# A change to a kernel

A Trainium2 kernel in raw Bass for eight cores. Each change is traced through the code before it is run; then its result is given, and at the end why.

## The inputs

From the reference program:

~~~python
kernel_name = 'mk_hybrid_d1_jaxref_1024_4c5985'
~~~

The reference program's inputs, by name, type and shape, before any split over the cores:

~~~text
L0_attn_a_x: float32 [8, 2048, 1024]
L0_attn_a_w_in: float32 [3072, 1024]
L0_attn_a_b_in: float32 [3072]
L0_attn_a_w_out: float32 [1024, 1024]
L0_attn_a_b_out: float32 [1024]
L0_attn_b_ln_g: float32 [1024]
L0_attn_b_ln_b: float32 [1024]
L0_attn_b_Wq: float32 [1024, 1024]
L0_attn_b_Wkv: float32 [1024, 128]
L0_attn_b_null_kv: float32 [2, 64]
L0_attn_b_null_attn_bias: float32 [16]
L0_attn_b_pb_w0: float32 [1, 1024]
L0_attn_b_pb_b0: float32 [1024]
L0_attn_b_pb_ln0_g: float32 [1024]
L0_attn_b_pb_ln0_b: float32 [1024]
L0_attn_b_pb_w1: float32 [1024, 1024]
L0_attn_b_pb_b1: float32 [1024]
L0_attn_b_pb_ln1_g: float32 [1024]
L0_attn_b_pb_ln1_b: float32 [1024]
L0_attn_b_pb_w2: float32 [1024, 16]
L0_attn_b_pb_b2: float32 [16]
L0_attn_b_Wo: float32 [1024, 1024]
L0_attn_b_out_ln_g: float32 [1024]
L0_attn_b_out_ln_b: float32 [1024]
L0_ffn_gate_W: float32 [1024, 8]
L0_ffn_W1: float32 [8, 1024, 512]
L0_ffn_b1: float32 [8, 512]
L0_ffn_W2: float32 [8, 512, 1024]
L0_ffn_b2: float32 [8, 1024]
L0_ffn_Ws1: float32 [1024, 512]
L0_ffn_bs1: float32 [512]
L0_ffn_Ws2: float32 [512, 1024]
L0_ffn_bs2: float32 [1024]
L0_ffn_route_scale: float32 []
~~~

## The kernel

This version passes the check below. Parts that the changes do not touch are left out, as marked.

~~~python
import contextlib
import numpy as np
import concourse.bass as bass
import concourse.mybir as mybir
from concourse.bass_utils import run_bass_kernel_spmd
F32 = mybir.dt.float32
BF16 = mybir.dt.bfloat16
AF = mybir.ActivationFunctionType
Alu = mybir.AluOpType
AX = mybir.AxisListType.X
NCORES = 8
L = 2048
D = 1024
NLT = 16
NHEAD = 16
DH = 64
# ... lines 17 to 22 stand in the diff
    nc = bass.Bass("TRN2", target_bir_lowering=False)
    def din(name, shape, dtype=F32):
        return nc.dram_tensor(name, shape, dtype, kind="ExternalInput").ap()
    X = din("x", [L, D])
# ... lines 27 to 29 left out
    BoutR = din("b_out_row", [1, D])
# ... lines 31 to 61 left out
    PbB2 = din("pb_b2c", [16, 1])
    PbW0T = din("pb_w0T", [128, 8])
    B0R = din("pb_b0_row", [1, D])
# ... lines 65 to 72 stand in the diff
    WinT_b = dscr("winT_b", [24, 128, 8, 128]).ap()
    WoutT_b = dscr("woutT_b", [8, 128, 1024]).ap()
    W1_b = dscr("w1_b", [8, 128, 4, 8, 128]).ap()
# ... lines 76 to 83 stand in the diff
    stack = contextlib.ExitStack()
    sm = {n: stack.enter_context(nc.semaphore(n)) for n in (
        "a_exp", "a_oproj", "a_pj", "a_pjm", "a_qk", "a_ratio", "a_recip",
# ... lines 87 to 89 left out
        "b_proj", "b_qev", "b_qk", "b_rb", "b_rec", "b_res",
        "b_rstd", "b_sumsq", "b_var", "b_vev", "b_vlog",
        "b_vmm", "b_vones", "b_vrev", "b_wscaled", "c_ones", "c_rs",
# ... lines 93 to 100 stand in the diff
        "ln_trans", "p_center", "p_l0", "p_l1",
        "p_l1_ev", "p_l2", "p_lnst",
        "p_act", "p_dve", "p_pe", "d_aw",
        "p_mask", "p_max", "p_mlog", "p_mrstd", "p_norm", "p_post",
        "p_silu0", "p_silu1", "p_sq", "p_stat", "p_tbl", "p_texp", "p_zero",
        "d_prow",
    )}
    for n in (
        "d_w1", "d_w2", "d_xs",
    ):
        sm[n] = [stack.enter_context(nc.semaphore(f"{n}{i}"))
                 for i in range(3)]
    for n in ("d_ys", "d_yg"):
        sm[n] = [stack.enter_context(nc.semaphore(f"{n}{i}"))
                 for i in range(4)]
    sm["d_x"] = [stack.enter_context(nc.semaphore(f"d_x{i}"))
                 for i in range(4)]
    sm["d_win"] = [stack.enter_context(nc.semaphore(f"d_win{i}"))
                   for i in range(6)]
    sm["d_eb"] = [stack.enter_context(nc.semaphore(f"d_eb{i}r"))
                  for i in range(4)]
    def sbuf(name, shape, dtype):
        return stack.enter_context(nc.sbuf_tensor(name, shape, dtype))
    stream = sbuf("stream", [128, NLT, 1024], F32)
    xnT = sbuf("xnT", [128, 8, 2048], BF16)
    arA = sbuf("arA", [128, 24576], BF16)
    arB = sbuf("arB", [128, 8192], BF16)
    arC = sbuf("arC", [128, 10240], BF16)
    arD = sbuf("arD", [128, 6144], BF16)
# ... lines 130 to 158 left out
        "p (a b) -> p a b", b=4)
    Sa = sbuf("Sa", [128, 2, 64], F32)
    Ra = sbuf("Ra", [128, 2, 64], F32)
# ... lines 162 to 172 stand in the diff
    psB = psB_h.ap()
    psA_bf = psA_h.ap().bitcast(BF16)
    psB_bf = psB_h.ap().bitcast(BF16)
    def cb(ar, off, shape):
        v = ar.ap()[:, off:off + int(np.prod(shape))]
        if len(shape) > 1:
            names = " ".join(f"d{i}" for i in range(len(shape)))
            v = v.rearrange(f"p ({names}) -> p {names}",
                            **{f"d{i}": s for i, s in enumerate(shape)})
        return v
    def cf(ar, off, shape):
        v = ar.ap().bitcast(F32)[:, off // 2:off // 2 + int(np.prod(shape))]
        if len(shape) > 1:
            names = " ".join(f"d{i}" for i in range(len(shape)))
            v = v.rearrange(f"p ({names}) -> p {names}",
                            **{f"d{i}": s for i, s in enumerate(shape)})
        return v
# ... lines 190 to 215 left out
    wring = cb(arC, 0, [6, 8, 128])
    esum = [cf(arC, 6144, [1024]), xn_tok.ap().rearrange(
        "p a c -> p (a c)").bitcast(F32)]
    escr = cb(arD, 0, [1024])
    RhT = cb(arD, 1024, [2, 128])[0:32, :, :]
    hsel = cb(arD, 1280, [16, 128])[0:32, :, :]
    boutR = cb(arD, 3328, [1024])[0:1, :]
    xtok = cb(arA, 0, [16, 1024])
    hsh = cb(arA, 16384, [2, 4, 512])
    ws1 = cb(arB, 0, [4, 8, 128])
# ... lines 226 to 232 stand in the diff
    ysb = cf(arA, 16384, [4, 1024])
    yg = [cf(arD, 0, [1024]), cf(arD, 2048, [1024]), cf(arD, 4096, [1024]),
          cf(arC, 6144, [1024])]
    xnTf = xnT.ap().rearrange("p a c -> p (a c)")
    w1r = [arC.ap()[:, 0:4096], xnTf[:, 0:4096], xnTf[:, 4096:8192]]
    w2r = [arC.ap()[:, 4096:8192], xnTf[:, 8192:12288], xnTf[:, 12288:16384]]
# ... lines 239 to 244 stand in the diff
    rs16 = [cf(arD, 5376 + 32 * i, [16]) for i in range(8)]
    rs8 = [cf(arD, 5632 + 16 * i, [8]) for i in range(3)]
    rcmp8 = cf(arD, 5680, [8, 8])
    rte = cf(arD, 5808, [NTILE])
# ... lines 249 to 254 stand in the diff
    ywork = cf(arD, 0, [1024])
    optT = xnT
    wq = cb(arB, 0, [8, 1024])
    wores = cb(arB, 0, [8, 1024])
    wkk = cb(arC, 0, [8, 128])
    wv = cb(arC, 1024, [8, 64])
    outg_b = cb(arC, 0, [1024])
    outb_b = cb(arC, 1024, [1024])
    kT = cb(arC, 2048, [2048])
    vA = cb(arC, 4096, [16, 128])
    ering = cb(arC, 6144, [3, 2, 512])
# ... lines 266 to 337 left out
    FFN_LN = (1, 3)
    def slot_loads(f, j):
        return f * ((NTILE - j % 3 + 2) // 3) + j // 3 + 1
    def ys_loads(f, i, q=0):
        return f * ((2 * NTILE - i + 3) // 4) + q // 4
    def ln_stats(v, st, lt):
        pa, g = lt % 2, (st - 1) * 16 + lt
        v.bn_stats(bnst[:, 2 * pa, :], stream[:, lt, 0:512])
        v.bn_stats(bnst[:, 2 * pa + 1, :],
                   stream[:, lt, 512:1024]).then_inc(sm["ln_stats"], 1)
# ... lines 348 to 351 left out
    def ln_rstd(a, st, lt):
        pa, g = lt % 2, (st - 1) * 16 + lt
        a.wait_ge(sm["ln_aggr"], g + 1)
        if g >= 2:
            a.wait_ge(sm["ln_norm"], g + 15)
        a.activation(lnscr[:, 4 * pa + 2:4 * pa + 3],
                     lnscr[:, 4 * pa + 1:4 * pa + 2], AF.Ln,
                     bias=eps2b[:] if st == 2 else epsb[:],
                     scale=1.00001 if st == 2 else 1.0
                     ).then_inc(sm["ln_log"], 1)
        a.wait_ge(sm["ln_log"], g + 1)
        a.activation(lnscr[:, 4 * pa + 3:4 * pa + 4],
                     lnscr[:, 4 * pa + 2:4 * pa + 3], AF.Exp,
                     scale=-0.5).then_inc(sm["ln_rstd"], 1)
# ... lines 366 to 369 left out
    def ln_norm(v, st, lt):
        pa, g = lt % 2, (st - 1) * 16 + lt
        v.wait_ge(sm["ln_rstd"], g + 1)
        v.tensor_scalar(xrow(st, lt), stream[:, lt, :],
# ... lines 374 to 376 left out
                        ).then_inc(sm["ln_norm"], 1)
    def ln_transpose(t, st, lt):
        base = 2048 + (lt % 2) * 1024
        t.wait_ge(sm["ln_norm"], st * 16 + lt + 1)
# ... lines 381 to 393 left out
        for i, lt in enumerate(lts):
# ... lines 395 to 398 left out
    def sync_prog(e):
        for dst, src in [(w0T, PbW0T), (posc, PosC),
# ... lines 401 to 406 left out
                         (routef[:], RouteF)]:
            e.dma_start(dst, src).then_inc(sm["d_const"], 16)
        e.wait_ge(sm["p_zero"], 1)
        e.wait_ge(sm["p_dve"], 11)
        for r in range(3):
# ... lines 412 to 429 stand in the diff
            e.dma_start(ebv(g, 0, n),
                        bass.AP(TBLh, (g % 8) * 2 * TW,
# ... lines 432 to 465 stand in the diff
        e.wait_ge(sm["p_zero"], 1)
        for r, src in enumerate([PbW0, B0R, OnesR]):
            e.dma_start(wrow[32 * r:32 * r + 1, :], src
                        ).then_inc(sm["d_cast"], 16)
        for dst, src in [(pbw2[:], PbW2t),
                         (ident[:], Ident), (gatesb[:], GateW),
                         (lnbTb[:], LnB), (nkz, NulKZ), (vnul, VNulP),
                         (flip, Flip), (routeb[:], RouteB)]:
# ... lines 474 to 489 left out
    def gpsimd_attn_a(e):
        e.wait_ge(sm["p_tbl"], 4)
# ... lines 492 to 494 left out
        for j in range(24):
# ... lines 496 to 502 left out
            if j == 11:
                for d_, s_ in [(W1_b, W1t), (Ws1_b, Ws1t), (W2_b, W2t),
                               (Ws2_b, Ws2t)]:
                    e.dma_start(d_, s_).then_inc(sm["d_ffn_cast"], 16)
    def gpsimd_ffn(e, f):
        e.wait_ge(sm["a_res" if f == 0 else "b_res"], 32 if f == 0 else 16)
# ... lines 509 to 550 stand in the diff
                    ).then_inc(sm["d_wq"], 16)
        e.wait_ge(sm["f_w2"], 2 * NTILE)
        e.dma_start(wkk, Wkkt).then_inc(sm["d_wkv"], 16)
        e.dma_start(wv, Wvt).then_inc(sm["d_wkv"], 16)
    def gpsimd_attn_b(e):
# ... lines 556 to 560 left out
        e.dma_start(outg_b, OutLnG.broadcast_to([128, D])
# ... lines 562 to 589 left out
        for lt in range(12, 16):
# ... lines 591 to 596 left out
    def tensor_pos_l0(e, rc, fcs):
        if rc > 1:
            e.wait_ge(sm["p_tbl"], rc - 1)
# ... lines 600 to 643 left out
    def tensor_attn_a(e):
        def job(kind, p, i):
# ... lines 646 to 672 left out
            mm.then_inc(sm["a_pjm"], 1)
        e.wait_ge(sm["ln_copy"], 16)
        e.wait_ge(sm["p_tbl"], 4)
# ... lines 676 to 678 left out
        for v in range(256):
# ... lines 680 to 684 left out
            for mc in range(2):
                for h in range(2):
                    hs = slice(64 * h, 64 * h + 64)
                    mm = e.matmul(abank(2 * v + h)[:, ts(mc, 512)],
# ... lines 689 to 691 left out
                    if mc == 1:
                        mm.then_inc(sm["a_qk"], 1)
# ... lines 694 to 698 left out
        for lt in range(NLT):
            if lt % 4 == 0:
                e.wait_ge(sm["a_pj"], A_INDEX[("spread", 7, lt // 4)] + 1)
            for dc in range(2):
# ... lines 703 to 706 left out
                for pp in range(0 if lt >= 12 else 7, 8):
                    mm = e.matmul(ps, vT[:, pp, ts(lt)],
# ... lines 709 to 711 left out
                if lt >= 12:
                    mm = e.matmul(ps, ones1[:], boutR[0:1, ts(dc, 512)],
                                  start=False, stop=True)
                mm.then_inc(sm["a_oproj"], 1)
    def tensor_ffn(e, f):
        st = FFN_LN[f]
        def gate(lt):
            e.wait_ge(sm["ln_copy"], st * 16 + lt + 1)
            for k in range(8):
                mm = e.matmul(psB[:, ts(lt, 8)], xnT[:, k, ts(lt)],
                              gatesb[:, k, :], start=(k == 0), stop=(k == 7))
            mm.then_inc(sm["f_gl"], 1)
        def shared1(lc):
            for m in range(4):
                if lc > 0:
                    e.wait_ge(sm["f_sgelu"], f * 16 + lc * 4 - 3 + m)
                for k in range(8):
                    mm = e.matmul(psA[:, ts(m, 512)], ws1[:, m, k, :],
                                  xnT[:, k, ts(lc, 512)],
                                  start=(k == 0), stop=(k == 7))
                mm.then_inc(sm["f_sw1"], 1)
        def shared2(lc):
            e.wait_ge(sm["f_sgelu"], f * 16 + lc * 4 + 4)
            for lt in range(4 * lc, 4 * lc + 4):
                if lt >= 2:
                    e.wait_ge(sm["f_sres"], f * 16 + lt - 1)
                for dc in range(2):
# ... lines 739 to 742 left out
                                 ws2[:, hc, ts(dc, 512)],
                                 start=(hc == 0), stop=False)
                    mm = e.matmul(o, g_extT[:, ts(lt)], b2e[:, ts(dc, 512)],
# ... lines 746 to 752 stand in the diff
                o = 2048 + a * 1024
                for k in range(8):
                    mm = e.transpose(psA_bf[:, o + k * 128:o + k * 128 + 128],
                                     xs[:, j % 3, a, ts(k)], ident[:])
                mm.then_inc(sm["f_t"], 1)
        def first(j):
            e.wait_ge(sm["d_w1"][j % 3], slot_loads(f, j) * 16)
            e.wait_ge(sm["f_xt"], 2 * (f * NTILE + j) + 2)
            for m in range(4):
                if j >= 1:
                    e.wait_ge(sm["f_gelu"],
                              4 * (f * NTILE + j - 1) + (m | 1) + 1)
                for k in range(8):
                    o = m * 1024 + k * 128
                    mm = e.matmul(psA[:, ts(m, 256)],
                                  w1r[j % 3][:, o:o + 128], xT[:, j % 2, k, :],
                                  start=(k == 0), stop=(k == 7))
                mm.then_inc(sm["f_w1"], 1)
        def second(j):
            e.wait_ge(sm["d_w2"][j % 3], slot_loads(f, j) * 16)
            e.wait_ge(sm["f_gelu"], 4 * (f * NTILE + j) + 4)
            for a in range(2):
                if j >= 1:
                    e.wait_ge(sm["f_yev"], 2 * (f * NTILE + j - 1) + a + 1)
                for dc in range(2):
                    for hc in range(4):
                        o = hc * 1024 + dc * 512
                        mm = e.matmul(psB[:, a * 1024 + dc * 512:
# ... lines 781 to 784 left out
                mm.then_inc(sm["f_w2"], 1)
        for lt in range(NLT):
# ... lines 787 to 789 left out
        gate(NLT - 1)
        e.wait_ge(sm["d_ws"], (f + 1) * 32)
        shared1(0)
        e.wait_ge(sm["f_m"], f + 1)
# ... lines 794 to 796 left out
        e.matmul(psB[:, 256:384], before, mb, start=True, stop=False)
        e.matmul(psB[:, 256:384], totb, tbefore, start=False, stop=True)
# ... lines 799 to 811 stand in the diff
        for lc in range(2, 4):
            shared1(lc)
# ... lines 814 to 816 left out
        rows(0)
        for j in range(NTILE):
            if j + 1 < NTILE:
                rows(j + 1)
# ... lines 821 to 824 left out
    def tensor_bproj(e, c, i):
# ... lines 826 to 832 left out
        for k in range(8):
            w = wkk[:, k, :] if i == 0 else wq[:, k, ts(i - 1)]
            mm = e.matmul(psA[:, ts(n % 4, 512)], w, xnT[:, k, ts(c, 512)],
                          start=(k == 0), stop=(k == 7))
        mm.then_inc(sm["b_proj"], 1)
    def tensor_bvalues(e, c):
        if c >= 1:
            e.wait_ge(sm["b_vev"], c)
        for j in range(4):
            for k in range(8):
                mm = e.matmul(psB[:, ts(j, 64)], xnT[:, k, ts(4 * c + j)],
                              wv[:, k, :], start=(k == 0), stop=(k == 7))
        mm.then_inc(sm["b_vmm"], 1)
# ... lines 846 to 851 left out
    def tensor_attn_b(e):
        e.wait_ge(sm["f_yev"], 2 * NTILE)
# ... lines 854 to 860 left out
        for k in range(8):
            mm = e.matmul(psB[0:1, 64:128], lnbTb[:, k:k + 1], wv[:, k, :],
                          start=(k == 0), stop=(k == 7))
        mm.then_inc(sm["b_bias_mm"], 1)
# ... lines 865 to 867 left out
        for lt in range(4):
# ... lines 869 to 886 left out
        def scores(g, n, t):
# ... lines 888 to 901 left out
            mm.then_inc(sm["b_qk"], 1)
        def values(g, n, t, r):
# ... lines 904 to 919 left out
            mm.then_inc(sm["b_av"], 1)
# ... lines 921 to 929 left out
        for lt in range(NLT):
# ... lines 931 to 933 left out
            for i in range(8):
                for dc in range(2):
                    mm = e.matmul(ybank(lt)[:, ts(dc, 512)],
# ... lines 937 to 939 left out
            mm.then_inc(sm["b_oproj"], 1)
    def scalar_prog(e):
        for lt in range(NLT):
# ... lines 943 to 947 left out
        e.activation(rcol[:, 2, :], rcol[:, 3, :], AF.Ln, bias=epsb[:],
                     scale=1.0).then_inc(sm["p_act"], 1)
# ... lines 950 to 953 left out
        for rc in range(4):
# ... lines 955 to 963 left out
            if rc == 0:
                e.wait_ge(sm["p_lnst"], 17)
                e.activation(lnb[:, 0, :], lnmv[:, :, 1], AF.Ln, bias=epsb[:],
                             scale=1.0).then_inc(sm["p_act"], 1)
# ... lines 968 to 973 left out
            for lt in range(4 * rc, 4 * rc + 4):
                if lt >= 4:
                    e.wait_ge(sm["ln_trans"], lt - 3)
                e.activation(xrow(0, lt), stream[:, lt, :], AF.Identity,
                             bias=lnb[:, 2, lt:lt + 1],
                             scale=lnb[:, 1, lt:lt + 1]
                             ).then_inc(sm["ln_norm"], 1)
# ... lines 981 to 988 left out
            for fc in range(8):
                e.wait_ge(sm["p_norm"], rc * 8 + fc + 1)
                e.activation(xh1[:, rc % 2, fc, :], h0[:, fc, :], AF.Silu,
                             bias=pbc[:, 5, fc:fc + 1],
                             scale=pbc[:, 4, fc:fc + 1]
# ... lines 994 to 996 left out
        e.activation(tblsb[:, 127:2175], tbl32, AF.Exp, bias=tb16[:, 1:2],
                     scale=1.0).then_inc(sm["p_texp"], 1)
        scalar_attn_a(e)
# ... lines 1000 to 1005 stand in the diff
                     bias=pbb2c[0:16, :], scale=1.0).then_inc(sm["p_tbl"], 1)
    def scalar_pos_silu0(e, rc):
        if rc >= 2:
            e.wait_ge(sm["p_l2"], rc - 1)
        for fc in range(8):
            e.wait_ge(sm["p_l0"], rc * 8 + fc + 1)
            e.activation(xh1[:, rc % 2, fc, :], psA[:, ts(fc % 2, 512)],
                         AF.Silu, bias=pbc[:, 2, fc:fc + 1],
                         scale=pbc[:, 1, fc:fc + 1]
                         ).then_inc(sm["p_silu0"], 1)
    def scalar_attn_a(e):
        for u in range(512):
# ... lines 1018 to 1027 left out
            else:
                if v >= 2:
                    e.wait_ge(sm["a_red"], v - 1)
                e.activation(esum[v % 2], abank(u), AF.Exp, bias=-CSTAB,
                             scale=0.125).then_inc(sm["a_exp"], 1)
    def scalar_ffn(e, f):
        for lt in range(NLT):
            ln_rstd(e, FFN_LN[f], lt)
        e.wait_ge(sm["f_gl"], (f + 1) * 16)
        e.activation(rt[0].rearrange("p a b -> p (a b)"), psB[:, 0:128],
                     AF.Sigmoid).then_inc(sm["f_sig"], 1)
        for lc in range(4):
            for m in range(4):
                e.wait_ge(sm["f_sw1"], f * 16 + lc * 4 + m + 1)
                if lc >= 2:
                    e.wait_ge(sm["f_sw2"], f * 16 + (lc - 2) * 4 + 4)
                e.activation(hsh[:, lc % 2, m, :], psA[:, ts(m, 512)],
                             AF.Gelu, bias=bs1T[:, m:m + 1], scale=1.0
                             ).then_inc(sm["f_sgelu"], 1)
        e.wait_ge(sm["f_b1"], f + 1)
        for j in range(NTILE):
            for m in range(4):
                e.wait_ge(sm["f_w1"], 4 * (f * NTILE + j) + (m | 1) + 1)
# ... lines 1051 to 1057 stand in the diff
            ln_rstd(e, 2, lt)
        e.wait_ge(sm["b_bias_ev"], 1)
        for c in range(4):
            for i in range(1, 9):
# ... lines 1062 to 1065 left out
                e.activation(qT[:, i - 1, ts(c, 512)], psA[:, ts(n % 4, 512)],
                             AF.Identity, bias=bqk[:, i - 1:i], scale=1.0
# ... lines 1068 to 1080 left out
        for g in range(NGEN):
            p = g % 8
            for n, t, r in slots(g):
# ... lines 1084 to 1090 left out
                else:
# ... lines 1092 to 1094 left out
                    e.activation(ering[:, r % 3, :, a:512],
                                 sbank(n)[:, :, a:512], AF.Exp, bias=-CSTAB,
                                 scale=0.125).then_inc(sm["b_exp"], 1)
# ... lines 1098 to 1100 left out
        def rstd(lt):
            e.wait_ge(sm["b_var"], 2 * lt + 2)
            e.activation(onrm[:, lt, 3:4], onrm[:, lt, 2:3], AF.Ln,
                         bias=epsb[:], scale=1.0).then_inc(sm["b_vlog"], 1)
            e.wait_ge(sm["b_vlog"], lt + 1)
            e.activation(onrm[:, lt, 2:3], onrm[:, lt, 3:4], AF.Exp,
                         scale=-0.5).then_inc(sm["b_rstd"], 1)
        for lt in range(NLT):
# ... lines 1109 to 1111 left out
            e.activation(biased[:, 0:1024], ybank(lt), AF.Identity,
                         scale=1.0 / 1024.0, accum_out=onrm[:, lt, 0:1]
# ... lines 1114 to 1121 left out
        rstd(NLT - 1)
    def vector_prog(e):
        for t, val in [(ones1, 1.0), (onesc, 1.0), (cm8, -CSTAB),
# ... lines 1125 to 1131 stand in the diff
        e.tensor_copy(rs_b[:], psB[:, 0:1]).then_inc(sm["c_rs"], 1)
        b0T = pbc[:, 0, :]
        e.tensor_tensor(pco[:, 0, :], w0T, w0T, Alu.mult)
# ... lines 1135 to 1139 left out
        e.tensor_reduce(pcs[:, 0:5], pco, axis=AX, op=Alu.add
# ... lines 1141 to 1150 left out
        e.tensor_scalar(rcol[:, 1, :], posc, pc5[:, 0:1], pc5[:, 5:6],
                        op0=Alu.mult, op1=Alu.add).then_inc(sm["p_dve"], 1)
# ... lines 1153 to 1157 left out
        e.tensor_scalar(rcol[:, 1, :], rcol[:, 2, :], pc5[:, 2:3], None,
                        op0=Alu.add).then_inc(sm["p_dve"], 1)
        e.wait_ge(sm["p_dve"], 7)
        e.tensor_tensor(rcol[:, 3, :], rcol[:, 1, :], rcol[:, 5, :],
                        Alu.subtract).then_inc(sm["p_dve"], 1)
# ... lines 1163 to 1174 left out
        for lt in range(NLT):
# ... lines 1176 to 1188 left out
        e.wait_ge(sm["p_tbl"], 4)
# ... lines 1190 to 1195 left out
        e.tensor_scalar(tb16[:, 3:4], tb16[:, 2:3], tb16[:, 1:2], -CSTAB,
                        op0=Alu.add, op1=Alu.add).then_inc(sm["p_max"], 1)
# ... lines 1198 to 1203 left out
        for lt in range(NLT):
# ... lines 1205 to 1247 left out
    def vector_attn_a(e):
# ... lines 1249 to 1273 left out
        for v in range(256):
# ... lines 1275 to 1279 left out
            e.tensor_reduce(Sa[:, p % 2, col:col + 1], esum[v % 2],
                            axis=AX, op=Alu.add).then_inc(sm["a_red"], 1)
            if v % 32 == 31:
                sa, ra = Sa[:, p % 2, :], Ra[:, p % 2, :]
                e.wait_ge(sm["a_red"], v + 1)
                e.tensor_tensor(sa[:, 0:32], sa[:, 0:32], sa[:, 32:64],
                                Alu.add).then_inc(sm["a_sum"], 1)
# ... lines 1287 to 1294 left out
        for n in range(32):
            ps = (psA, psB)[n % 6 // 4][:, ts(n % 6 % 4, 512)]
            dst = stream[:, n // 2, ts(n % 2, 512)]
            e.wait_ge(sm["a_oproj"], n + 1)
            e.scalar_tensor_tensor(dst, ps, 1.0, dst, op0=Alu.mult,
                                   op1=Alu.add).then_inc(sm["a_res"], 1)
        e.wait_ge(sm["a_res"], 32)
    def vector_route(e, f):
# ... lines 1303 to 1309 stand in the diff
            e.wait_ge(sm["f_rt"], n[0])
        def over8(x):
            return x.unsqueeze(2).broadcast_to([128, 16, 8])
        def over16(x):
            return x.unsqueeze(1).broadcast_to([128, 16, 8])
        e.wait_ge(sm["f_sig"], f + 1)
        done(e.tensor_scalar(sc, sg, rs_b[:, 0:1], None, op0=Alu.mult))
        done(e.tensor_reduce(m1, sc, axis=AX, op=Alu.max))
        done(e.tensor_tensor(eq, sc, over8(m1), Alu.is_equal))
        done(e.tensor_tensor(cd, eq, over16(em8), Alu.mult))
        done(e.tensor_reduce(a1, cd, axis=AX, op=Alu.min))
# ... lines 1321 to 1323 left out
        done(e.tensor_reduce(m2, sc2, axis=AX, op=Alu.max))
        done(e.tensor_tensor(eq, sc2, over8(m2), Alu.is_equal))
        done(e.tensor_tensor(cd, eq, over16(em8), Alu.mult))
        done(e.tensor_reduce(a2, cd, axis=AX, op=Alu.min))
        done(e.tensor_tensor(oh2, over16(em8), over8(a2), Alu.is_equal))
        e.tensor_tensor(mb.rearrange("p (a b) -> p a b", a=16), oh1, oh2,
                        Alu.add).then_inc(sm["f_m"], 1)
        e.tensor_tensor(tot, m1, m2, Alu.add).then_inc(sm["f_gsum"], 1)
        e.wait_ge(sm["f_tot"], f + 1)
        e.tensor_copy(totb, psB[:, 128:256]).then_inc(sm["f_totb"], 1)
        e.wait_ge(sm["f_gsum"], f + 1)
        done(e.reciprocal(inv, tot))
        e.wait_ge(sm["f_rank"], f + 1)
        done(e.tensor_tensor(
            rcmp8, psB[:, 384:392].unsqueeze(2).broadcast_to([128, 8, 8]),
            bnd.unsqueeze(1).broadcast_to([128, 8, 8]), Alu.is_gt))
        done(e.tensor_reduce(nt, rcmp8, axis=AX, op=Alu.add))
        done(e.tensor_tensor(rcmp8, low, nt.unsqueeze(1)
                             .broadcast_to([128, 8, 8]), Alu.mult))
        done(e.tensor_reduce(base, rcmp8, axis=AX, op=Alu.add))
        e.tensor_tensor(incl, base, nt, Alu.add)
        done(e.scalar_tensor_tensor(
            pos, over16(base), 256.0,
            psB[:, 256:384].rearrange("p (a b) -> p a b", a=16),
            op0=Alu.mult, op1=Alu.add))
        e.tensor_tensor(eq, oh1, pos, Alu.mult)
# ... lines 1350 to 1358 stand in the diff
        done(e.tensor_tensor(eq, oh2, over8(gwt[:, 1, :]), Alu.mult))
# ... lines 1360 to 1375 stand in the diff
        done(e.tensor_tensor(
            rb1, roh.unsqueeze(2).broadcast_to([128, NTILE, 4, 8]),
            b1T[:].rearrange("p (e m) -> p m e", m=4).unsqueeze(1)
# ... lines 1379 to 1385 stand in the diff
        e.wait_ge(sm["f_gtr"], f + 1)
        e.tensor_copy(g_extT, psB_bf[0:9, 2048:4096]
                      ).then_inc(sm["f_gext"], 1)
        for lt in range(NLT):
            e.wait_ge(sm["f_sw2"], f * 16 + lt + 1)
            for dc in range(2):
                o = stream[:, lt, ts(dc, 512)]
# ... lines 1393 to 1397 left out
        def rows(j):
            for a in range(2):
                e.wait_ge(sm["f_t"], 2 * (f * NTILE + j) + a + 1)
                if j >= 2:
                    e.wait_ge(sm["f_w1"], 4 * (f * NTILE + j - 2) + 4)
                e.tensor_copy(xT[:, j % 2, :, ts(a)],
                              psA_bf[:, 2048 + a * 1024:3072 + a * 1024]
                              .rearrange("p (k c) -> p k c", k=8)
                              ).then_inc(sm["f_xt"], 1)
        def results(j):
            for a in range(2):
                q = 2 * j + a
                e.wait_ge(sm["f_w2"], 2 * (f * NTILE + j) + a + 1)
                if f * 4 + q >= 4:
                    e.wait_ge(sm["d_ys"][q % 4], ys_loads(f, q % 4, q) * 16)
                e.tensor_copy(ysb[:, q % 4, :],
                              psB[:, a * 1024:a * 1024 + 1024]
                              ).then_inc(sm["f_yev"], 1)
# ... lines 1416 to 1422 left out
    def vector_combine(e, f, lt):
        for c in range(2):
            i = 2 * lt + c
            e.wait_ge(sm["d_yg"][i % 4], (f * 8 + i // 4 + 1) * 16)
            if c == 1:
                e.wait_ge(sm["f_first"], f * 16 + lt + 1)
# ... lines 1429 to 1431 left out
            op.then_inc(sm["f_first" if c == 0 else "f_res"], 1)
    def vector_bkv(e, c, step):
        if step == 0:
            e.wait_ge(sm["b_proj"], c * 9 + 1)
            e.tensor_scalar(
# ... lines 1437 to 1439 left out
                bqk[:, 8:9], None, op0=Alu.add).then_inc(sm["b_kev"], 1)
# ... lines 1441 to 1443 left out
            e.tensor_tensor(vtmp,
                            psB[:, 0:256].rearrange("p (a d) -> p a d", a=4),
                            bass.AP(bvb, 0, [[64, 128], [0, 4], [1, 64]]),
                            Alu.add).then_inc(sm["b_vev"], 1)
# ... lines 1448 to 1452 left out
    def vector_attn_b(e):
        e.memset(vA[:, :, 64:128], 1.0).then_inc(sm["b_vones"], 1)
        vector_combine(e, 0, 0)
        e.wait_ge(sm["f_res"], 1)
# ... lines 1457 to 1467 left out
        for lt in range(NLT):
            ln_norm(e, 2, lt)
            if lt + 1 < NLT:
                vector_combine(e, 0, lt + 1)
                e.wait_ge(sm["f_res"], lt + 2)
# ... lines 1473 to 1530 left out
        for lt in range(NLT):
# ... lines 1532 to 1544 left out
            e.scalar_tensor_tensor(stream[:, lt, :], yw, onrm[:, lt, 2:3],
                                   stream[:, lt, :], op0=Alu.mult,
                                   op1=Alu.add).then_inc(sm["b_res"], 1)
# ... lines 1548 to 1555 left out
def _host_prep(inputs):
# ... lines 1557 to 1584 left out
        np.concatenate([b2, bs2.reshape(1, D)], axis=0))
# ... lines 1586 to 1594 left out
        np.concatenate([Wk, Wk], axis=1).reshape(8, 128, 128)
# ... lines 1596 to 1627 left out
    d["pos_col"] = np.ascontiguousarray(
        np.arange(L, dtype=f).reshape(16, 128).T)
    d["ones_row"] = np.ones((1, D), f)
    d["pb_b0_row"] = gi("L0_attn_b_pb_b0").reshape(1, D)
# ... lines 1632 to 1635 left out
        hs[1, qt, qt, 64:128] = 1.0
    d["headsel"] = np.ascontiguousarray(hs.reshape(32, 2048))
    i8, i128 = np.arange(8), np.arange(128)
# ... lines 1639 to 1652 stand in the diff
    shared = _host_prep(inputs)
    x = np.asarray(inputs["L0_attn_a_x"], np.float32)
    nc = build_nc()
    in_maps = []
    for core in range(NCORES):
# ... lines 1658 to 1661 left out
    return np.stack([res.results[c]["out"] for c in range(NCORES)], axis=0)
~~~

## The check

Each version is built for the chip and then run in the instruction-level simulator with its race detector on. The run must end, and the outputs must be finite and agree with the reference within bounds. A version can fail by a data race, a semaphore race, a deadlock, NaN or inf, wrong values, a read of memory that it has not written, or a refusal by the build. The simulator fills memory that was never written with NaN and refuses most reads of bytes that still belong to an earlier tile. The race detector takes semaphore waits and drains, with what follows from them, as order. Queue order serves between TensorE's matmuls and transposes, except in the row-tile case below; on another engine it does not order a compute instruction's write after an earlier compute instruction's read, whatever the distance. It also counts as data races, when nothing orders them, two engines on one PSUM bank and 32-partition quadrant, reads included; two matmuls from different row tiles of one tiling mode into one bank and quadrant; and two Pool instructions in which different Q7 cores both read or both write the same 16 partitions, the cores being counted from each operand's start partition. A wait on an engine's compute instruction covers its earlier compute instructions. Most reads of SBUF or PSUM bytes last written under another tensor's name are refused, padding included.

## Change 1, to the kernel above

~~~diff
--- before.py
+++ after.py
@@ -17,6 +17,9 @@
 CSTAB = 8.0
 TW = 2176
 NTILE = 4096 // 256 + 7
+NCOL = 2 * NTILE
+TILE = [8 * (k % 3) + k // 3 for k in range(NTILE)]
+NYS = 4096 + 128
 def ts(i, n=128):
     return slice(i * n, (i + 1) * n)
 def build_nc():
@@ -65,8 +68,8 @@
     PosC = din("pos_col", [128, 16])
     Ident = din("ident", [128, 128])
     HeadSel = din("headsel", [32, 2048])
-    RouteF = din("route_f", [128, 112])
-    RouteB = din("route_b", [128, 392])
+    RouteF = din("route_f", [128, 184])
+    RouteB = din("route_b", [128, 536])
     OUT = nc.dram_tensor("out", [L, D], F32, kind="ExternalOutput").ap()
     def dscr(name, shape, dtype=BF16):
         return nc.dram_tensor(name, shape, dtype, kind="Internal")
@@ -76,8 +79,8 @@
     W2_b = dscr("w2_b", [8, 128, 4, 1024]).ap()
     Ws1_b = dscr("ws1_b", [128, 4, 8, 128]).ap()
     Ws2_b = dscr("ws2_b", [128, 4, 1024]).ap()
-    XS = dscr("xs", [NTILE * 256, D]).ap()
-    YS = dscr("ys", [NTILE * 256, D], F32).ap()
+    XN = dscr("xn", [L, D]).ap()
+    YS = dscr("ys", [NYS, D], F32).ap()
     TBLh = dscr("tbl", [NHEAD, TW])
     TBL = TBLh.ap()
     NBh = dscr("nullb", [NHEAD, 1], F32)
@@ -93,8 +96,8 @@
         "d_cast", "d_const", "d_eb0",
         "d_ffn_cast", "d_nb", "d_out", "d_outln",
         "d_pbw1", "d_tbl", "d_wkv", "d_wo", "d_wq",
-        "d_b2", "d_scat", "d_ws", "d_zero", "f_b1", "f_first", "f_gb",
-        "f_gelu", "f_gext", "f_gl", "f_gsum", "f_gtr", "f_m", "f_pos", "f_rank",
+        "d_b2", "d_xn", "d_ws", "f_oh", "f_map", "f_xidx", "f_b1", "f_first", "f_gb",
+        "f_gelu", "f_gext", "f_gl", "f_gsum", "f_gtr", "f_m", "f_rank",
         "f_res", "f_rt", "f_sgelu", "f_sig", "f_sres", "f_sw1", "f_sw2",
         "f_t", "f_tot", "f_totb", "f_w1", "f_w2", "f_widx", "f_xt", "f_yev",
         "ln_aggr", "ln_copy", "ln_log", "ln_norm", "ln_rstd", "ln_stats",
@@ -162,11 +165,10 @@
     bqk = sbuf("bqk", [128, 9], F32)
     gwt = sbuf("gwt", [128, 2, 16], F32)
     gext = sbuf("gext", [128, 16, 9], BF16)
-    posu = sbuf("posu", [128, 2, 16], mybir.dt.uint32)
     widx = sbuf("widx", [128, NTILE], mybir.dt.uint32)
     b1all = sbuf("b1all", [128, NTILE, 4], F32)
-    routef = sbuf("routef", [128, 112], F32)
-    routeb = sbuf("routeb", [128, 392], BF16)
+    routef = sbuf("routef", [128, 184], F32)
+    routeb = sbuf("routeb", [128, 536], BF16)
     psA_h = stack.enter_context(nc.psum_tensor("psA", [128, 2048], F32))
     psB_h = stack.enter_context(nc.psum_tensor("psB", [128, 2048], F32))
     psA = psA_h.ap()
@@ -226,7 +228,10 @@
     ws2 = cb(arB, 4096, [4, 1024])
     g_extT = cb(arD, 0, [2048])[0:9, :]
     b2e = cb(arD, 2048, [1024])[0:9, :]
-    zrow = cb(arC, 8192, [1024])
+    xidx = arC.ap().bitcast(mybir.dt.uint32)[:, 4096:4096 + NCOL]
+    yidx = arC.ap().bitcast(mybir.dt.uint32)[:, 4160:4160 + NCOL]
+    ohx = cb(arA, 7680, [32, 3, NCOL])
+    ohb = cb(arA, 12288, [32, 128])
     xs = cb(arA, 0, [3, 2, 1024])
     xT = cb(arA, 6144, [2, 8, 256])
     hd = cb(arA, 10240, [2, 4, 256])
@@ -239,6 +244,9 @@
     em8, bnd = routef[:, 0:8], routef[:, 8:16]
     low = routef[:, 16:80].rearrange("p (a b) -> p a b", a=8)
     tno, pidx, eno = routef[:, 80:103], routef[:, 103:104], routef[:, 104:112]
+    pidx1, padx, pady = (routef[:, 112 + i:113 + i] for i in range(3))
+    skipc, colno = routef[:, 115:115 + NTILE], routef[:, 138:138 + NCOL]
+    iota, ltno = routeb[:, 392:520], routeb[:, 520:536]
     before, tbefore = routeb[:, 0:128], routeb[:, 128:256]
     esel, ones128 = routeb[:, 256:264], routeb[:, 264:392]
     rt = [cf(arD, 3072 + 256 * i, [16, 8]) for i in range(9)]
@@ -249,6 +257,12 @@
     rcmpt = cf(arD, 3072, [NTILE, 8])
     rb1 = cf(arD, 3072, [NTILE, 4, 8])
     roh = cf(arD, 4608, [NTILE, 8])
+    p12 = cf(arD, 5376 + 32 * 6, [32])
+    phi = cf(arD, 4976, [32])
+    plow = cb(arD, 5040, [32])
+    rsk, rwi = (cf(arD, 3456 + 64 * i, [NTILE]) for i in range(2))
+    rmap = cf(arD, 3456, [3, NCOL])
+    rno, rtk, rxi, ryi = (cf(arD, 3072 + 96 * i, [NCOL]) for i in range(4))
     mb = cb(arD, 5864, [128])
     totb = cb(arD, 5992, [128])
     qT = cb(arA, 0, [8, 2048])
@@ -412,18 +426,18 @@
             e.dma_start(prow[32 * r:32 * r + 1, :],
                         rowst[16 * r:16 * r + 16, :]
                         ).then_inc(sm["d_prow"], 16)
-        e.wait_ge(sm["p_tbl"], 1)
-        e.dma_start(XS.rearrange("(n p) c -> p n c", p=128),
-                    zrow.unsqueeze(1).broadcast_to([128, NTILE * 2, 1024])
-                    ).then_inc(sm["d_zero"], 16)
         sync_ffn(e, 0)
         e.wait_ge(sm["d_tbl"], 16)
         for i in range(4):
             e.wait_ge(sm["d_ys"][i], ys_loads(1, i) * 16)
+        for i in range(4):
+            sync_results(e, 0, i)
         e.dma_start(arA.ap()[:, EBASE:EBASE + 8192].rearrange(
             "p (h x) -> p h x", h=16),
             bass.AP(TBLh, 0, [[1, 128], [TW, 16], [1, 512]])
             ).then_inc(sm["d_eb0"], 16)
+        for i in range(4, 2 * NLT):
+            sync_results(e, 0, i)
         for g in range(8, NGEN):
             n = EBN[g // 8]
             e.wait_ge(sm["b_mul"], TILE0[eb_last(g) + 1])
@@ -432,34 +446,26 @@
                                 [[1, 128], [TW, 2], [1, n]])
                         ).then_inc(sm["d_eb"][g % 4], 16)
         sync_ffn(e, 1)
-        for lt in range(NLT):
-            e.wait_ge(sm["f_res"], 16 + lt + 1)
-            e.dma_start(OUT[ts(lt), :], stream[:, lt, :]
-                        ).then_inc(sm["d_out"], 16)
+        for i in range(4):
+            e.wait_ge(sm["d_ys"][i], ys_loads(2, i) * 16)
+        for i in range(2 * NLT):
+            sync_results(e, 1, i)
         e.wait_ge(sm["d_out"], NLT * 16)
     def sync_ffn(e, f):
         e.wait_ge(sm["a_res" if f == 0 else "b_res"], 32 if f == 0 else 16)
         e.wait_ge(sm["d_ffn_cast"], 64)
         e.dma_start(ws1, Ws1_b).then_inc(sm["d_ws"], 16)
         e.dma_start(ws2, Ws2_b).then_inc(sm["d_ws"], 16)
-        e.wait_ge(sm["d_scat"], (f + 1) * 512)
-        def load(j):
-            if j >= 3:
-                e.wait_ge(sm["f_t"], 2 * (f * NTILE + j - 3) + 2)
-            e.dma_start(xs[:, j % 3, :, :], XS[ts(j, 256), :].rearrange(
-                "(a p) c -> p a c", p=128)).then_inc(sm["d_xs"][j % 3], 16)
-        for j in range(3):
-            load(j)
-        for j in range(NTILE + 1):
-            if j + 3 < NTILE:
-                load(j + 3)
-            if j == 0:
-                continue
-            for a in range(2):
-                q = 2 * (j - 1) + a
-                e.wait_ge(sm["f_yev"], f * NTILE * 2 + q + 1)
-                e.dma_start(YS[ts(q), :], ysb[:, q % 4, :]
-                            ).then_inc(sm["d_ys"][q % 4], 16)
+        for lt in range(NLT):
+            e.wait_ge(sm["ln_norm"], FFN_LN[f] * 16 + lt + 1)
+            e.dma_start(XN[ts(lt), :], xtok[:, lt, :]
+                        ).then_inc(sm["d_xn"], 16)
+    def sync_results(e, f, i):
+        if i >= 4:
+            e.wait_ge(sm["f_res"], f * 16 + (i - 4) // 2 + 1)
+        e.dma_start(yg[i % 4],
+                    YS[0:4096, :].rearrange("(l p c) d -> l p c d", p=128, c=2)
+                    [i // 2, :, i % 2, :]).then_inc(sm["d_yg"][i % 4], 16)
     def gpsimd_prog(e):
         e.memset(wrow, 0.0)
         e.memset(prow, 0.0).then_inc(sm["p_zero"], 1)
@@ -509,42 +515,62 @@
         e.dma_start(b2e, B2E).then_inc(sm["d_b2"], 16)
         e.wait_ge(sm["d_ffn_cast"], 64)
         e.wait_ge(sm["f_widx"], f + 1)
-        def weights(j):
-            if j >= 3:
-                e.wait_ge(sm["f_w1"], 4 * (f * NTILE + j - 3) + 4)
-            elif j >= 1:
-                e.wait_ge(sm["f_sw1"], (f + 1) * 16)
-            at = bass.IndirectOffsetOnAxis(ap=widx[:, j:j + 1], axis=0)
-            e.indirect_dma_start(w1r[j % 3], None, W1_b.rearrange(
-                "e p m k c -> (e p) (m k c)"), at
-                ).then_inc(sm["d_w1"][j % 3], 16)
-            if j >= 3:
-                e.wait_ge(sm["f_w2"], 2 * (f * NTILE + j - 3) + 2)
-            e.indirect_dma_start(w2r[j % 3], None, W2_b.rearrange(
-                "e p h c -> (e p) (h c)"), at
-                ).then_inc(sm["d_w2"][j % 3], 16)
-        weights(0)
-        e.wait_ge(sm["d_zero"], 16)
-        for lt in range(NLT):
-            for c in range(2):
-                e.indirect_dma_start(
-                    XS, bass.IndirectOffsetOnAxis(ap=posu[:, c, lt:lt + 1],
-                                                  axis=0),
-                    xtok[:, lt, :], None).then_inc(sm["d_scat"], 16)
-        for j in range(1, NTILE):
-            weights(j)
+        def at(idx, c):
+            return bass.IndirectOffsetOnAxis(ap=idx[:, c:c + 1], axis=0)
+        def weights1(k):
+            if k >= 3:
+                e.wait_ge(sm["f_w1"], 4 * (f * NTILE + k - 3) + 4)
+            e.indirect_dma_start(w1r[k % 3], None, W1_b.rearrange(
+                "e p m k c -> (e p) (m k c)"), at(widx, TILE[k]),
+                bounds_check=lim[0], oob_is_err=False
+                ).then_inc(sm["d_w1"][k % 3], 16)
+        def weights2(k):
+            if k >= 3:
+                e.wait_ge(sm["f_w2"], 2 * (f * NTILE + k - 3) + 2)
+            e.indirect_dma_start(w2r[k % 3], None, W2_b.rearrange(
+                "e p h c -> (e p) (h c)"), at(widx, TILE[k]),
+                bounds_check=lim[0], oob_is_err=False
+                ).then_inc(sm["d_w2"][k % 3], 16)
+        def rows(k):
+            if k >= 3:
+                e.wait_ge(sm["f_t"], 2 * (f * NTILE + k - 3) + 2)
+            for a in range(2):
+                e.indirect_dma_start(xs[:, k % 3, a, :], None, XN,
+                                     at(xidx, 2 * TILE[k] + a),
+                                     bounds_check=lim[1], oob_is_err=False
+                                     ).then_inc(sm["d_xs"][k % 3], 16)
+        def results(k):
+            for a in range(2):
+                q = 2 * k + a
+                e.wait_ge(sm["f_yev"], f * NTILE * 2 + q + 1)
+                e.indirect_dma_start(YS, at(yidx, 2 * TILE[k] + a),
+                                     ysb[:, q % 4, :], None,
+                                     bounds_check=lim[2], oob_is_err=False
+                                     ).then_inc(sm["d_ys"][q % 4], 16)
+        lim = [e.to_reg(n) for n in (1023, L - 1, NYS - 1)]
+        weights1(0)
+        weights2(0)
+        e.wait_ge(sm["d_xn"], (f + 1) * 256)
+        e.wait_ge(sm["f_xidx"], f + 1)
+        for k in range(3):
+            rows(k)
+        e.wait_ge(sm["f_sw1"], (f + 1) * 16)
+        for k in (1, 2):
+            weights1(k)
+            weights2(k)
+        rows(3)
+        for k in range(NTILE):
+            if k + 4 < NTILE:
+                rows(k + 4)
+            if k + 3 < NTILE:
+                weights1(k + 3)
+            if k >= 1:
+                results(k - 1)
+                if k + 2 < NTILE:
+                    weights2(k + 2)
+        results(NTILE - 1)
         if f == 0:
             gpsimd_bweights(e)
-        for i in range(4):
-            e.wait_ge(sm["d_ys"][i], ys_loads(f + 1, i) * 16)
-        for i in range(2 * NLT):
-            lt, c = i // 2, i % 2
-            if i >= 4:
-                e.wait_ge(sm["f_res"], f * 16 + (i - 4) // 2 + 1)
-            e.indirect_dma_start(
-                yg[i % 4], None, YS,
-                bass.IndirectOffsetOnAxis(ap=posu[:, c, lt:lt + 1], axis=0)
-                ).then_inc(sm["d_yg"][i % 4], 16)
     def gpsimd_bweights(e):
         e.wait_ge(sm["f_sw2"], 16)
         e.dma_start(wq, Wqm.rearrange("a p c -> p a c")
@@ -746,7 +772,7 @@
                                   start=False, stop=True)
                 mm.then_inc(sm["f_sw2"], 1)
         def rows(j):
-            e.wait_ge(sm["d_xs"][j % 3], slot_loads(f, j) * 16)
+            e.wait_ge(sm["d_xs"][j % 3], slot_loads(f, j) * 32)
             for a in range(2):
                 if j >= 1:
                     e.wait_ge(sm["f_xt"], 2 * (f * NTILE + j - 1) + a + 1)
@@ -799,13 +825,20 @@
         e.matmul(psB[:, 384:392], totb, esel, start=True, stop=True
                  ).then_inc(sm["f_rank"], 1)
         shared1(1)
+        e.wait_ge(sm["f_oh"], f + 1)
+        for g in [*range(16, 32), *range(16)]:
+            n = 3 if g >= 16 else 2
+            mm = e.matmul(psB[:, 512:512 + n * NCOL], ohb[:, g, :],
+                          ohx[:, g, 0:n, :].rearrange("p a c -> p (a c)"),
+                          start=(g == 16), stop=(g == 15))
+        mm.then_inc(sm["f_map"], 1)
         e.wait_ge(sm["f_gb"], f + 1)
         for lt in range(NLT):
             mm = e.transpose(psB_bf[0:9, 2048 + lt * 128:2176 + lt * 128],
                              gext[:, lt, :], ident[:])
         mm.then_inc(sm["f_gtr"], 1)
         e.wait_ge(sm["f_gext"], f + 1)
-        e.wait_ge(sm["f_widx"], f + 1)
+        e.wait_ge(sm["f_xidx"], f + 1)
         e.wait_ge(sm["d_b2"], (f + 1) * 16)
         shared2(0)
         shared2(1)
@@ -1000,6 +1033,10 @@
         scalar_ffn(e, 0)
         scalar_attn_b(e)
         scalar_ffn(e, 1)
+        for lt in range(NLT):
+            e.wait_ge(sm["f_res"], 16 + lt + 1)
+            e.dma_start(OUT[ts(lt), :], stream[:, lt, :]
+                        ).then_inc(sm["d_out"], 16)
     def scalar_pos_table(e, rc):
         e.wait_ge(sm["p_l2"], rc + 1)
         e.activation(tbl32[:, ts(rc, 512)], psA[0:16, 0:512], AF.Identity,
@@ -1051,7 +1088,7 @@
                 if j >= 2:
                     e.wait_ge(sm["f_w2"], 2 * (f * NTILE + j - 2) + 2)
                 e.activation(hd[:, j % 2, m, :], psA[:, ts(m, 256)], AF.Gelu,
-                             bias=b1all[:, j, m:m + 1], scale=1.0
+                             bias=b1all[:, TILE[j], m:m + 1], scale=1.0
                              ).then_inc(sm["f_gelu"], 1)
     def scalar_attn_b(e):
         for lt in range(4):
@@ -1125,7 +1162,6 @@
                        (epsb, 1e-5), (eps2b, 1e-10)]:
             e.memset(t[:], val)
         e.wait_ge(sm["d_const"], 17 * 16)
-        e.memset(zrow, 0.0)
         e.memset(gext[:, :, 8:9], 1.0)
         e.memset(ones1f[:], 1.0).then_inc(sm["c_ones"], 1)
         e.wait_ge(sm["p_pe"], 1)
@@ -1303,7 +1339,7 @@
         sg, sc, eq, oh1, sc2, cd, oh2, ga, pos = rt
         m1, a1, m2, a2, tot, inv, p1, p2 = rs16
         nt, base, incl = rs8
-        n = [f * 28]
+        n = [f * 36]
         def done(op):
             op.then_inc(sm["f_rt"], 1)
             n[0] += 1
@@ -1350,9 +1386,38 @@
         done(e.tensor_tensor(cd, oh2, pos, Alu.mult))
         e.tensor_reduce(p1, eq, axis=AX, op=Alu.add)
         done(e.tensor_reduce(p2, cd, axis=AX, op=Alu.add))
-        e.tensor_copy(posu[:, 0, :], p1)
-        e.tensor_copy(posu[:, 1, :], p2).then_inc(sm["f_pos"], 1)
-        e.wait_ge(sm["f_pos"], f + 1)
+        done(e.tensor_scalar(phi, p12, 1.0 / 128.0, -63.5 / 128.0,
+                             op0=Alu.mult, op1=Alu.add))
+        done(e.tensor_scalar(phi, phi, 12582912.0, 12582912.0,
+                             op0=Alu.add, op1=Alu.subtract))
+        e.scalar_tensor_tensor(plow, phi, -128.0, p12, op0=Alu.mult,
+                               op1=Alu.add)
+        done(e.tensor_tensor(
+            ohx[:, :, 2, :], phi.unsqueeze(2).broadcast_to([128, 32, NCOL]),
+            colno.unsqueeze(1).broadcast_to([128, 32, NCOL]), Alu.is_equal))
+        e.tensor_tensor(ohb, plow.unsqueeze(2).broadcast_to([128, 32, 128]),
+                        iota.unsqueeze(1).broadcast_to([128, 32, 128]),
+                        Alu.is_equal)
+        e.tensor_scalar(ohx[:, :, 0, :], ohx[:, :, 2, :], pidx1, None,
+                        op0=Alu.mult)
+        for c in range(2):
+            i = e.tensor_tensor(
+                ohx[:, ts(c, 16), 1, :], ohx[:, ts(c, 16), 2, :],
+                ltno.unsqueeze(2).broadcast_to([128, 16, NCOL]), Alu.mult)
+        i.then_inc(sm["f_oh"], 1)
+        done(e.tensor_tensor(
+            rcmpt, incl.unsqueeze(1).broadcast_to([128, NTILE, 8]),
+            tno.unsqueeze(2).broadcast_to([128, NTILE, 8]), Alu.is_le))
+        done(e.tensor_reduce(rte, rcmpt, axis=AX, op=Alu.add))
+        done(e.tensor_scalar(rte, rte, 7.0, None, op0=Alu.min))
+        e.memset(rsk[:, 0:1], 0.0)
+        e.tensor_scalar(rwi, rte, 128.0, pidx, op0=Alu.mult, op1=Alu.add)
+        done(e.tensor_tensor(rsk[:, 1:NTILE], rte[:, 1:NTILE],
+                             rte[:, 0:NTILE - 1], Alu.is_equal))
+        done(e.tensor_tensor(rsk, rsk, skipc, Alu.mult))
+        e.tensor_tensor(widx[:], rwi, rsk, Alu.add
+                        ).then_inc(sm["f_widx"], 1)
+        e.wait_ge(sm["f_widx"], f + 1)
         e.tensor_tensor(gwt[:, 0, :], m1, inv, Alu.mult)
         done(e.tensor_tensor(gwt[:, 1, :], m2, inv, Alu.mult))
         e.tensor_tensor(ga, oh1, over8(gwt[:, 0, :]), Alu.mult)
@@ -1360,16 +1425,22 @@
         e.tensor_tensor(gext[:, :, 0:8], ga, eq, Alu.add
                         ).then_inc(sm["f_gb"], 1)
         e.wait_ge(sm["f_gb"], f + 1)
-        done(e.tensor_tensor(
-            rcmpt, incl.unsqueeze(1).broadcast_to([128, NTILE, 8]),
-            tno.unsqueeze(2).broadcast_to([128, NTILE, 8]), Alu.is_le))
-        done(e.tensor_reduce(rte, rcmpt, axis=AX, op=Alu.add))
-        done(e.tensor_scalar(rte, rte, 7.0, None, op0=Alu.min))
-        done(e.tensor_scalar(cd.rearrange("p a b -> p (a b)")[:, 0:NTILE],
-                             rte, 128.0, pidx, op0=Alu.mult, op1=Alu.add))
-        e.tensor_copy(widx[:], cd.rearrange("p a b -> p (a b)")[:, 0:NTILE]
-                      ).then_inc(sm["f_widx"], 1)
-        e.wait_ge(sm["f_widx"], f + 1)
+        e.wait_ge(sm["f_map"], f + 1)
+        done(e.tensor_copy(rmap.rearrange("p a c -> p (a c)"),
+                           psB[:, 512:512 + 3 * NCOL]))
+        mp, ml, mc = (rmap[:, i, :] for i in range(3))
+        e.tensor_scalar(rno, mp, 0.0, None, op0=Alu.is_equal)
+        done(e.scalar_tensor_tensor(rtk, ml, 128.0, mp, op0=Alu.mult,
+                                    op1=Alu.add))
+        e.scalar_tensor_tensor(rxi, rno, padx, rtk, op0=Alu.mult, op1=Alu.add)
+        done(e.scalar_tensor_tensor(ryi, rtk, 2.0, mc, op0=Alu.mult,
+                                    op1=Alu.add))
+        e.tensor_scalar(xidx, rxi, -1.0, None, op0=Alu.add)
+        done(e.scalar_tensor_tensor(ryi, rno, pady, ryi, op0=Alu.mult,
+                                    op1=Alu.add))
+        e.tensor_scalar(yidx, ryi, -2.0, None, op0=Alu.add
+                        ).then_inc(sm["f_xidx"], 1)
+        e.wait_ge(sm["f_xidx"], f + 1)
         done(e.tensor_tensor(
             roh, rte.unsqueeze(2).broadcast_to([128, NTILE, 8]),
             eno.unsqueeze(1).broadcast_to([128, NTILE, 8]), Alu.is_equal))
@@ -1379,7 +1450,7 @@
             .broadcast_to([128, NTILE, 4, 8]), Alu.mult))
         e.tensor_reduce(b1all[:], rb1, axis=AX, op=Alu.add
                         ).then_inc(sm["f_b1"], 1)
-        assert n[0] == f * 28 + 28, n
+        assert n[0] == f * 36 + 36, n
     def vector_ffn(e, f):
         ln_vector(e, FFN_LN[f], list(range(NLT)))
         vector_route(e, f)
@@ -1639,14 +1710,21 @@
     row = np.concatenate([i8 - 8, 256 * i8,
                           (i8[:, None] > i8[None, :]).reshape(64),
                           np.arange(NTILE)]).astype(f)
+    kept = i128 % 8 == i128 // 8 // 2
+    place = np.stack([i128, i128 + 1, np.where(kept, i128, 4096 + i128) + 1,
+                      np.where(kept, 4096, 8192) + i128 + 2], axis=1)
+    more = np.array([k not in (0, 8, 16) for k in range(NTILE)])
+    skip = 1024 * more[None, :] * ~kept[:, None]
+    rows = np.tile(np.arange(NCOL), (128, 1))
     d["route_f"] = np.ascontiguousarray(np.concatenate(
-        [np.tile(row, (128, 1)), i128.reshape(128, 1).astype(f),
-         np.tile(i8.astype(f), (128, 1))], axis=1))
+        [np.tile(row, (128, 1)), place[:, 0:1], np.tile(i8, (128, 1)),
+         place[:, 1:4], skip, rows], axis=1).astype(f))
     t, ex = i128 // 8, i128 % 8
     d["route_b"] = np.ascontiguousarray(np.concatenate(
         [i128[:, None] < i128[None, :],
          (t[:, None] < t[None, :]) & (ex[:, None] == ex[None, :]),
-         ex[:, None] == i8[None, :], np.ones((128, 128), bool)],
+         ex[:, None] == i8[None, :], np.ones((128, 128), bool),
+         np.tile(i128, (128, 1)), np.tile(np.arange(16), (128, 1))],
         axis=1).astype(f))
     return d
 def kernel(**inputs):
~~~

### Trace

1. The diff in order.
- Constants: `NCOL = 46`, `TILE`, `NYS = 4224`.
- `RouteF` goes to 184 columns and `RouteB` to 536, in DRAM and SBUF alike.
- `XS` becomes `XN` [2048, 1024]; `YS` becomes 4224 rows.
- Semaphores: `d_scat`, `d_zero` and `f_pos` go; `d_xn`, `f_oh`, `f_map` and `f_xidx` come.
- `posu` and `zrow` go; `xidx` and `yidx` lie in `arC`, `ohx` and `ohb` in `arA`.
- Scratch views `p12`, `phi`, `plow`, `rsk`, `rwi`, `rmap`, `rno` and the rest lie in `arD`.
- Sync: the `XS` zero-fill goes; `sync_ffn` stores `xtok` to `XN`; `sync_results` reads `YS`.
- Pool: indirect gathers with bounds for weights and rows, and a scatter of results.
- TensorE: `d_xs` counts by 32; 32 map matmuls into `psB[:, 512:650]`; a wait moves to `f_xidx`.
- ScalarE: stores `OUT`, and uses bias column `TILE[j]`.
- Vector: new one-hots, skip logic and index maps; host tables follow.

2. Table columns. `RouteF`: 103 + 1 + 8 + 3 + 23 + 46 = 184, and `colno` = 138:184. `RouteB`: 392 + 128 + 16 = 536. Both fit the slices.

3. `TILE` for k = 0, 1, 2, 3, 21, 22 gives 0, 8, 16, 1, 7, 15; k = 20 gives 22. Each ring slot sees consecutive tiles, and `more` is false at 0, 8 and 16. Could a skipped weight load leave the wrong expert? `rsk` is set only where `rte[t] == rte[t-1]`, whose weights are in that slot already; the first load of each slot is full. Skipped indices are at least 1024, above the limit 1023. This closes.

4. The `f_rt` count. Removed `done` calls: four (`rcmpt`, reduce, min, `cd`). Added: `phi` twice, `ohx`, then `rcmpt`, reduce, min, then `rsk` twice, then `rmap`, `rtk`, `ryi` twice, which is 12. 28 - 4 + 12 = 36, equal to the assertion.

5. Scratch in `arD`. `p12` starts at 5568, where `rs16[6]` and `rs16[7]` (`p1`, `p2`) lie side by side. `phi` 4976:5040 and `plow` 5040:5072 lie inside `ga` (4864:5120), which is written only after the `f_widx` wait. `rcmpt` ends at 3440, below `rsk` at 3456. `rmap` 3456:3732 overlaps `eq`, whose last reader precedes `wait_ge(sm["f_gb"], f + 1)`. No overlap is live.

6. Values. For pos 0 and 127, (pos - 63.5)/128 is -0.496 and 0.496, both rounding to 0, so `phi` is the block and `plow` the offset. The map sums p + 1, lt and the c flag; `g` from 16 up carries three groups with `start` at 16, and the c = 0 group adds the first two only. `xidx` = 128·lt + p and `yidx` = 2·token + c, matching `(l p c)` in `sync_results`. Empty slots give 4096 + p or, on kept partitions, p. The numbers agree.

7. PSUM: the map output is 138 fp32 columns in bank 1 of `psB`, one bank. Vector reads `psB[:, 256:392]` in bank 0, and reads the map after `f_map`. `shared2` now waits for `f_xidx`, which follows that read.

8. `ohx` and `ohb` addresses. `ohx = cb(arA, 7680, [32, 3, NCOL])` covers 4416 elements, 7680:12096. `ohb` covers 12288:16384. `xtok = cb(arA, 0, [16, 1024])` covers 0:16384, so row 7 (7168:8192) is partly under `ohx`, and row 15 (15360:16384) is under `ohb`. Who else touches rows 7 to 15 at that time?

9. Sync: `e.wait_ge(sm["ln_norm"], FFN_LN[f] * 16 + lt + 1)`, then `e.dma_start(XN[ts(lt), :], xtok[:, lt, :]).then_inc(sm["d_xn"], 16)`. For f = 0, lt = 0 waits for 17, lt = 7 for 24 and lt = 15 for 32. Each DMA reads an `xtok` row and tells its end only through `d_xn`, 16 × 16 = 256 per FFN. Is Vector's first write of `ohx[:, :, 2, :]` held until then?

10. Vector's waits before that write. `done` waits on `f_rt`, its own. `f_sig` comes from ScalarE after `f_gl`. `f_tot` and `f_rank` come from TensorE, which waits on `ln_copy`, `d_ws` and `f_m`. `d_ws` belongs to the `ws1` and `ws2` loads, issued before the `XN` stores, and covers none of them. By the Trainium skill's DMA page, DMAs are ordered only by a completion semaphore, and the issuing queue does not give order.

11. Could an omitted line wait on `d_xn`? The name is new in this change, so every use stands in the diff: the declaration, the sync increment, and Pool's `e.wait_ge(sm["d_xn"], (f + 1) * 256)`. Pool reaches its wait only after `f_widx`, which Vector raises after the `ohx` and `ohb` writes. No path leads back from `d_xn` to those writes. The version before had a Vector write of this kind nowhere between `xtok` and its scatter; routing scratch lay in `arD`. So the read of `xtok[:, 7:16, :]` by the stores and the writes of `ohx` and `ohb` are unordered, in both FFNs.

12. The Pool gathers into `xs` come after `d_xn`, so they do not meet the stores. `xT` (6144:10240) and `hd` (10240:14336) overlap `ohx` and `ohb`, but come after `f_map`. Stale rows in `xs` after a skipped gather hold earlier `arA` data, which was written. In the scatter, kept pad rows 4096 + p may be named by several DMAs with only `f_yev` between issues; that is a second possible unordered write, to rows nobody reads.

13. `rows` on TensorE waits for `slot_loads * 32`, matching two gathers of 16. The ring order on Pool (rows, weights1, results, weights2) waits on `f_t`, `f_w1`, `f_yev` and `f_w2` of earlier tiles only, so no cycle appears.

14. Forecast: the arithmetic, counts and layout hold. The certain fault is the one-hot write into `arA` over rows that the `XN` stores may still be reading, present on every schedule because no wait links `d_xn` to Vector. The race detector should report it first; the pad-row scatter is a lesser candidate of the same kind.

Verdict before the run: it fails with a data race (chance of passing: 6 in 100).

### Result

The version failed with a data race.

~~~text
RaceCondition: Single-core race (core 0)
WRITE(arA) without proper synchronization with prior op READ(arA) that updates d_xn to 128, but this WRITE only waited on d_xn >= 0. The prior op is SDMA packets on HWDGE queue of SP (qSPDynamicHW) engines 0,1,2,3,4,5,6,7,8,9,10,11,12,13,14,15 (#29 on engine 0).
Prior Instruction I-20142 :  SP DMACopy out=[dt.bfloat16@xn_set+917504:[[1024, 128], [1, 1024]]] in=[dt.bfloat16@arA_set+7168:[[24576, 128], [1, 1024]]] queue=qSPDynamicHW mode=Copy oob_is_err=True cce_op=AluOpType.bypass single_packet=False ant_dge_precooked=True  update:S[d_xn]+=16
Current Instruction I-13045 : DVE TensorTensor out=[dt.bfloat16@arA_set+7772:[[24576, 128], [138, 32], [1, 46]]] in=[dt.float32@arD_set+2488:[[3072, 128], [1, 32], [0, 46]], dt.float32@routef_set+138:[[184, 128], [0, 32], [1, 46]]] op=AluOpType.is_equal  update:S[f_rt]++1
~~~

## Trying a fix

Steps 9 to 11 found it: I-20142 stores row 7 (arA+7168), I-13045 writes ohx[:, :, 2, :] at arA+7772, and Vector waited on d_xn for 0. Vector needs all 256 per FFN. Step 12's scatters sharing pad rows likewise need the previous d_ys.

~~~diff
--- before.py
+++ after.py
@@ -544,4 +544,7 @@
                 q = 2 * k + a
                 e.wait_ge(sm["f_yev"], f * NTILE * 2 + q + 1)
+                if q >= 1:
+                    e.wait_ge(sm["d_ys"][(q - 1) % 4],
+                              (ys_loads(f, (q - 1) % 4, q - 1) + 1) * 16)
                 e.indirect_dma_start(YS, at(yidx, 2 * TILE[k] + a),
                                      ysb[:, q % 4, :], None,
@@ -1391,4 +1394,5 @@
         done(e.tensor_scalar(phi, phi, 12582912.0, 12582912.0,
                              op0=Alu.add, op1=Alu.subtract))
+        e.wait_ge(sm["d_xn"], (f + 1) * 256)
         e.scalar_tensor_tensor(plow, phi, -128.0, p12, op0=Alu.mult,
                                op1=Alu.add)
~~~

All sixteen stores then end before ohx or ohb is written; they need only ln_norm and earlier work, so Vector's wait closes no cycle. Each scatter waits for one issued earlier on Pool, and the next increment of that semaphore comes after the wait. The f_rt count stays 36. The remaining risk is a fault that the first race hid, in an omitted arC or arD user or in the moved result loads. Chance of passing: 77 in 100.

The patched version passed the check.

The run confirms the `d_xn` wait, which cures the fault (no chip run), though later routing no longer overlaps the stores. No run tested the `d_ys` waits alone. `sync_results` reads only `YS[0:4096, :]`, so no result takes a pad row. They add more order than the values need and give up overlap between scatters. "Each scatter waits" is false of q = 0: `if q >= 1`.

## Why change 1 failed

Rule: by the Trainium skill's DMA page, a DMA is known to be finished when its completion semaphore has its full count, so a compute engine that overwrites what a DMA reads must come after that count where, as here, nothing else shows the DMA finished. Before the change, `xtok` was read by Pool's scatters; sync waited for `d_scat` at (f + 1) * 512 before it loaded `xs`, and the writes of `xT` and `hd` followed those loads. On a chip, a late store could put one-hot values into `XN`, which the expert rows are gathered from. How often that happens was not run.

The trace in hindsight. Steps 8 to 11 decided it, and they hold.

Step 12 is false in "`hd` (10240:14336)" and in its overlap with "`ohx` and `ohb`": [2, 4, 256] is 2048 elements, so `hd` is 10240:12288. It overlaps `ohx` but not `ohb`, which starts at 12288; `xT` (6144:10240) misses `ohb` too.

Step 12's second doubt, several scatters naming pad row 4096 + p, stays open: the first run stopped earlier, and the patched version orders the scatters, so its pass does not tell whether the check would have reported them. Step 6's values for empty slots hold for `xidx` only: by `pady`, `yidx` there is 8192 + p, or 4096 + p on kept partitions, as step 12 uses it.

To carry over. When a change lays new compute scratch over a buffer that a new DMA store reads, check that the writing engine waits, directly or through another engine, for that store's full completion count before its first write.
